# A change to a kernel

A Trainium2 kernel in Tile for eight cores. Each change is traced through the code before it is run; then its result is given, and at the end why.

## The inputs

From the reference program:

~~~python
kernel_name = 'mk_flamingo_gated_d2_seqx_r8_74a391'
~~~

The reference program's inputs, by name, type and shape, before any split over the cores:

~~~text
x: bfloat16 [8, 128, 128]
ctx_1024: bfloat16 [8, 120, 128]
g_xattn: bfloat16 [2]
g_ffn: bfloat16 [2]
L0_xattn_ln_gamma: bfloat16 [128]
L0_xattn_ln_beta: bfloat16 [128]
L0_xattn_w_q: bfloat16 [128, 1024]
L0_xattn_w_kv: bfloat16 [128, 2048]
L0_xattn_w_out: bfloat16 [1024, 128]
L0_xattn_b_out: bfloat16 [128]
L0_xattn_gate: bfloat16 [1]
L0_ffn_gate_w: bfloat16 [128, 8]
L0_ffn_gate_b: bfloat16 [8]
L0_ffn_w1: bfloat16 [8, 128, 256]
L0_ffn_b1: bfloat16 [8, 256]
L0_ffn_w2: bfloat16 [8, 256, 128]
L0_ffn_b2: bfloat16 [8, 128]
L1_xattn_Wq: bfloat16 [128, 128]
L1_xattn_bq: bfloat16 [128]
L1_xattn_Wk: bfloat16 [128, 128]
L1_xattn_bk: bfloat16 [128]
L1_xattn_Wv: bfloat16 [128, 128]
L1_xattn_bv: bfloat16 [128]
L1_ffn_Wr1: bfloat16 [128, 32]
L1_ffn_br1: bfloat16 [32]
L1_ffn_Wr2: bfloat16 [32, 8]
L1_ffn_br2: bfloat16 [8]
L1_ffn_Ws1: bfloat16 [128, 512]
L1_ffn_bs1: bfloat16 [512]
L1_ffn_Ws2: bfloat16 [512, 128]
L1_ffn_bs2: bfloat16 [128]
L1_ffn_We1: bfloat16 [8, 128, 512]
L1_ffn_be1: bfloat16 [8, 512]
L1_ffn_We2: bfloat16 [8, 512, 128]
L1_ffn_be2: bfloat16 [8, 128]
~~~

## The kernel

This version passes the check below.

~~~python
import concourse.bass as bass
from concourse import mybir
from concourse.libnrt import (
    PhysicalAddress,
    get_dma_mask_from_physical,
    logical_to_physical_core_id,
)
from concourse.masks import make_identity
ALL8 = ("core_a", "core_b", "hbm")
BF = mybir.dt.bfloat16
F32 = mybir.dt.float32
ACT = mybir.ActivationFunctionType
ALU = mybir.AluOpType
AX = mybir.AxisListType
EPS = 1e-5
def input_shard_spec():
    return {"x": (ALL8, None, None), "ctx_1024": (ALL8, None, None)}
def gather_and_store(tc, out, mine, landing):
    nc = tc.nc
    with tc.collective(replica_groups=[list(range(8))], shared_outs=[landing[:]], sems=1) as cc:
        (recv,) = cc.sems
        for arm in tc.SwitchCoreId([mybir.EngineType.Pool]):
            rank = arm.logical % 8
            base = arm.logical - rank
            phys = [logical_to_physical_core_id(base + r, arm.node_id_4, trn_type="TRN2") for r in range(8)]
            root = phys[0]
            if rank == 0:
                total = 2 * sum(bin(get_dma_mask_from_physical(p, root)).count("1") for p in phys[1:])
                cc.wait_entry_barrier(synchronizes=[landing[:]])
                cc.wait_inc(recv, total, acquire=[landing[:]])
            else:
                pa = PhysicalAddress.from_phys(root, node_id=arm.node_id_4)
                for h in range(2):
                    cc.remote_dma(
                        landing[:, rank - 1, h * 128:(h + 1) * 128], mine[h * 64:(h + 1) * 64, :],
                        remote_sem=recv, pid=pa.pnc, routing_id=pa.rid,
                        dma_engine_mask=get_dma_mask_from_physical(arm.pa.phys, root),
                    )
        for h, eng in enumerate((nc.sync, nc.scalar)):
            eng.dma_start(out=out[0, :, :].rearrange("(i h) c -> h i c", h=2)[h], in_=mine[h * 64:(h + 1) * 64, :])
        nc.sync.dma_start(out=out[1:8, :, :].rearrange("r (i h) c -> i r (h c)", h=2), in_=landing[:])
def kernel(tc, ins, outs):
    nc = tc.nc
    with (
        tc.tile_pool(name="w", bufs=1) as W,
        tc.tile_pool(name="ps", bufs=1, space=bass.MemoryType.PSUM) as PS,
    ):
        E = mybir.EngineType
        with tc.manual_schedule(engines={E.PE, E.Activation, E.DVE, E.Pool, E.SP}):
            mine, landing = layers(tc, ins, W, PS)
        gather_and_store(tc, outs[0], mine, landing)
def layers(tc, ins, W, PS):
    nc = tc.nc
    V, S, PE, G = nc.vector, nc.scalar, nc.tensor, nc.gpsimd
    def w(shape, name, dt=BF):
        return W.tile(shape, dt, name=name, tag=name)
    def bank(i, name, shape=(128, 512), dt=F32):
        return PS.tile(list(shape), dt, name=name, tag=f"b{i}")
    col = lambda ap: ap.rearrange("(p o) -> p o", o=1)
    row = lambda ap: ap.rearrange("(o n) -> o n", o=1)
    xin = w([128, 128], "xin")
    x0 = w([128, 128], "x0", F32)
    order = w([128, 128], "order")
    ctx = w([120, 128], "ctx")
    wq = w([128, 1024], "wq")
    wkv = w([128, 2048], "wkv")
    wo = w([128, 8, 128], "wo")
    gw = w([128, 8], "gw")
    w1 = w([128, 8, 256], "w1")
    w2 = w([128, 8, 2, 128], "w2")
    aq = w([128, 128], "aq")
    ak = w([128, 128], "ak")
    av = w([128, 128], "av")
    wr1 = w([128, 128], "wr1")
    wr2 = w([128, 8], "wr2")
    ws1 = w([128, 512], "ws1")
    ws2 = w([128, 4, 128], "ws2")
    we1 = w([128, 8, 512], "we1")
    we2 = w([128, 8, 4, 128], "we2")
    cols = w([128, 4], "cols")
    br1 = w([128, 1], "br1")
    b1 = w([128, 256], "b1")
    be1 = w([128, 512], "be1")
    rows = w([1, 8 + 8 + 8 + 128 * 2], "rows")
    b2 = w([128, 128], "b2")
    be2 = w([128, 128], "be2")
    zero = w([128, 256], "zero")
    ones = w([128, 128], "ones")
    ident = w([128, 128], "ident")
    eps128 = w([128, 1], "eps128", F32)
    epst2 = w([128, 1], "epst2", F32)
    landing = w([64, 7, 256], "landing")
    vaug = w([120, 16, 65], "vaug")
    wfB = w([128, 128], "wfB")
    v1 = w([120, 129], "v1")
    nc.sync.dma_start(out=xin[:], in_=ins["x"][0])
    nc.scalar.dma_start(out=ctx[:], in_=ins["ctx_1024"][0])
    nc.gpsimd.dma_start(out=cols[:, 0:1], in_=col(ins["L0_xattn_ln_gamma"][:]))
    nc.gpsimd.dma_start(out=cols[:, 1:2], in_=col(ins["L0_xattn_ln_beta"][:]))
    V.memset(zero[:], 0.0)
    V.memset(ones[:], 1.0)
    V.memset(eps128[:], EPS * 128 * 128)
    V.memset(epst2[:], EPS * EPS)
    V.memset(vaug[:, :, 64:65], 1.0)
    V.memset(v1[:, 128:129], 1.0)
    V.memset(wr1[:], 0.0)
    V.memset(wr2[:], 0.0)
    V.memset(br1[:], 0.0)
    V.memset(br1[32:33, :], 1.0)
    V.memset(wfB[:], 0.0)
    wkv_in, wq_in = ins["L0_xattn_w_kv"], ins["L0_xattn_w_q"]
    nc.sync.dma_start(out=wkv[:, 0:512], in_=wkv_in[:, 0:512])
    nc.scalar.dma_start(out=wq[:, 0:512], in_=wq_in[:, 0:512])
    nc.sync.dma_start(out=wkv[:, 512:1024], in_=wkv_in[:, 512:1024])
    nc.sync.dma_start(out=wq[:, 512:1024], in_=wq_in[:, 512:1024])
    nc.sync.dma_start(out=wkv[:, 1024:2048], in_=wkv_in[:, 1024:2048])
    S.preload_act_table_set("natural_log_exp_and_others")
    make_identity(nc, ident[:])
    G.tensor_copy(order[:].rearrange("t (h i) -> t h i", h=2), ident[:].rearrange("t (i h) -> t h i", h=2))
    nc.gpsimd.dma_start(out=rows[:, 0:2], in_=row(ins["g_xattn"][:]))
    nc.gpsimd.dma_start(out=rows[:, 2:4], in_=row(ins["g_ffn"][:]))
    nc.gpsimd.dma_start(out=rows[:, 4:5], in_=row(ins["L0_xattn_gate"][:]))
    nc.gpsimd.dma_start(out=rows[:, 24:152], in_=row(ins["L0_xattn_b_out"][:]))
    G.memset(b1[:], 0.0)
    G.memset(b2[:], 0.0)
    nc.gpsimd.dma_start(out=b1[0:8, :], in_=ins["L0_ffn_b1"][:])
    nc.gpsimd.dma_start(out=gw[:], in_=ins["L0_ffn_gate_w"][:])
    nc.gpsimd.dma_start(out=rows[:, 8:16], in_=row(ins["L0_ffn_gate_b"][:]))
    nc.gpsimd.dma_start(out=cols[:, 3:4], in_=col(ins["L1_xattn_bk"][:]))
    nc.gpsimd.dma_start(out=b2[0:8, :], in_=ins["L0_ffn_b2"][:])
    nc.gpsimd.dma_start(out=cols[:, 2:3], in_=col(ins["L1_xattn_bq"][:]))
    nc.gpsimd.dma_start(out=rows[:, 152:280], in_=row(ins["L1_xattn_bv"][:]))
    G.memset(be1[:], 0.0)
    G.memset(be2[:], 0.0)
    nc.gpsimd.dma_start(out=be1[0:8, :], in_=ins["L1_ffn_be1"][:])
    nc.gpsimd.dma_start(out=be1[8:9, :], in_=row(ins["L1_ffn_bs1"][:]))
    nc.gpsimd.dma_start(out=wr1[:, 0:32], in_=ins["L1_ffn_Wr1"][:])
    nc.gpsimd.dma_start(out=wr2[0:32, :], in_=ins["L1_ffn_Wr2"][:])
    nc.gpsimd.dma_start(out=br1[0:32, :], in_=col(ins["L1_ffn_br1"][:]))
    nc.gpsimd.dma_start(out=wr2[32:33, :], in_=row(ins["L1_ffn_br2"][:]))
    nc.gpsimd.dma_start(out=be2[0:8, :], in_=ins["L1_ffn_be2"][:])
    nc.gpsimd.dma_start(out=be2[8:9, :], in_=row(ins["L1_ffn_bs2"][:]))
    G.memset(ws1[0:1, 0:1], 0.0)
    G.memset(landing[:], 0.0)
    nc.sync.dma_start(out=wo[:], in_=ins["L0_xattn_w_out"].rearrange("(t p) c -> p t c", p=128))
    nc.sync.dma_start(out=ak[:], in_=ins["L1_xattn_Wk"][:])
    nc.sync.dma_start(out=aq[:], in_=ins["L1_xattn_Wq"][:])
    nc.sync.dma_start(out=w1[:], in_=ins["L0_ffn_w1"].rearrange("e c h -> c e h"))
    nc.sync.dma_start(out=w2[:], in_=ins["L0_ffn_w2"].rearrange("e (p j) c -> p e (j c)", j=2))
    nc.sync.dma_start(out=av[:], in_=ins["L1_xattn_Wv"][:])
    nc.sync.dma_start(out=ws1[:], in_=ins["L1_ffn_Ws1"][:])
    nc.sync.dma_start(out=we1[:], in_=ins["L1_ffn_We1"].rearrange("e c h -> c e h"))
    nc.sync.dma_start(out=ws2[:], in_=ins["L1_ffn_Ws2"].rearrange("(p j) c -> p (j c)", j=4))
    nc.sync.dma_start(out=we2[:], in_=ins["L1_ffn_We2"].rearrange("e (p j) c -> p e (j c)", j=4))
    one1 = ones[0:1, :]
    dm = bank(7, "dm")
    def idle(n, cols_=256, t=dm):
        for _ in range(n):
            PE.matmul(t[:, 0:cols_], zero[:, 0:128], zero[:, 0:cols_], start=True, stop=True)
    def ln_stats(x, name):
        st = w([128, 6], name + "_st", F32)
        V.bn_stats(st[:], x)
        mv = w([128, 2], name + "_mv", F32)
        V.bn_aggr(mv[:], st[:])
        return mv
    def ln_apply(x, mv, rs, name, cols_=None):
        xn = w([128, 128], name + "_xn")
        V.tensor_scalar(xn[:], x, mv[:, 0:1], rs[:], ALU.subtract, ALU.mult)
        tp = bank(0, name + "_tp", (128, 128), BF)
        PE.transpose(tp[:], xn[:], (cols_ or ident)[:])
        return tp
    def ln_center(x, tot, name, b):
        sq = w([128, 128], name + "_sq")
        ss = w([128, 1], name + "_ss", F32)
        S.activation(sq[:], x[:], ACT.Square, accum_out=ss[:])
        nd = w([128, 1], name + "_nd", F32)
        V.scalar_tensor_tensor(nd[:], tot[:], tot[:], eps128[:], ALU.mult, ALU.subtract, reverse1=True)
        xc = w([128, 128], name + "_xc")
        V.tensor_scalar(xc[:], x[:], 128.0, tot[:], ALU.mult, ALU.subtract)
        tp = bank(b, name + "_tp", (128, 128), BF)
        PE.transpose(tp[:], xc[:], ident[:])
        xcT = w([128, 128], name + "_xcT")
        V.tensor_copy(xcT[:], tp[:])
        return xcT, ss, nd
    def ln_scale(xcT, ss, nd, name, b):
        lv = w([128, 1], name + "_lv", F32)
        S.activation(lv[:], ss[:], ACT.Ln, scale=128.0, bias=nd[:])
        rs = w([128, 1], name + "_rs")
        S.activation(rs[:], lv[:], ACT.Exp, scale=-0.5)
        R = bank(b, name + "_R", (128, 128))
        PE.matmul(R[:], rs[:].to_broadcast([128, 128]), ident[:], start=True, stop=True)
        xT = w([128, 128], name + "_xT")
        V.tensor_tensor(xT[:], xcT[:], R[:], ALU.mult)
        return xT
    idle(11)
    mv = ln_stats(xin[:], "ln0")
    ctp = bank(6, "ctp", (128, 120), BF)
    PE.transpose(ctp[:], ctx[:], ident[0:120, 0:120])
    ctxT = w([128, 120], "ctxT")
    V.tensor_copy(ctxT[:], ctp[:])
    lv = w([128, 1], "lv0", F32)
    S.activation(lv[:], mv[:, 1:2], ACT.Ln, scale=1.0 + EPS, bias=epst2[:])
    rs = w([128, 1], "rs0", F32)
    S.activation(rs[:], lv[:], ACT.Exp, scale=-0.5)
    xp = bank(5, "xp", (128, 128))
    PE.matmul(xp[:], order[:], xin[:], start=True, stop=True)
    sum0 = w([128, 1], "sum0", F32)
    S.activation(x0[:], xp[:], ACT.Copy, accum_out=sum0[:])
    idle(2)
    kT = w([128, 8, 120], "kT")
    qT = w([128, 8, 128], "qT")
    kps = [bank(1, "kp0"), bank(2, "kp1")]
    def k_mm(t):
        for j in range(4):
            p = 4 * t + j
            PE.matmul(kps[t][:, j * 120:(j + 1) * 120], wkv[:, p * 128:(p + 1) * 128], ctxT[:], start=True, stop=True)
    def k_copy(t):
        S.copy(kT[:, 4 * t:4 * t + 4, :], kps[t][:, 0:480].rearrange("p (j k) -> p j k", k=120))
    k_mm(0)
    tp = ln_apply(xin[:], mv, rs, "ln0", order)
    k_copy(0)
    k_mm(1)
    xT = w([128, 128], "xT0")
    V.tensor_scalar(xT[:], tp[:], cols[:, 0:1], cols[:, 1:2], ALU.mult, ALU.add)
    qps = []
    for i in range(4):
        qp = bank(3 + i, f"qp{i}")
        qps.append(qp)
        for j in range(2):
            p = 2 * i + j
            PE.matmul(qp[:, j * 128:(j + 1) * 128], wq[:, p * 128:(p + 1) * 128], xT[:], start=True, stop=True)
    def q_copy(i, copy):
        copy(qT[:, 2 * i:2 * i + 2, :], qps[i][:, 0:256].rearrange("p (j k) -> p j k", k=128))
    k_copy(1)
    q_copy(0, V.tensor_copy)
    q_copy(1, S.copy)
    q_copy(2, V.tensor_copy)
    mean0 = w([128, 1], "mean0", F32)
    V.tensor_scalar(mean0[:], sum0[:], 1.0 / 128, None, ALU.mult)
    q_copy(3, S.copy)
    sps = {}
    nmax = w([128, 4, 4], "nmax")
    pT = w([120, 4, 512], "pT")
    half = [slice(0, 64), slice(64, 128)]
    def s_mm(t, b):
        for par in range(2):
            sps[2 * t + par] = bank(b[par], f"sp{2 * t + par}")
        for j in range(4):
            for par in range(2):
                r = half[par]
                PE.matmul(sps[2 * t + par][:, j * 120:(j + 1) * 120], qT[r, 4 * t + j, :], kT[r, 4 * t + j, :], start=True, stop=True)
    def s_max(g):
        V.tensor_reduce(nmax[:, g, :], sps[g][:, 0:480].rearrange("p (j k) -> p j k", k=120), AX.X, ALU.max, negate=True)
    vps = {}
    def v_mm(t, b):
        vps[t] = bank(b, f"vp{t}")
        PE.matmul(vps[t][0:120, :], ctxT[:], wkv[:, 1024 + 512 * t:1536 + 512 * t], start=True, stop=True)
    def v_copy(t):
        S.copy(vaug[:, 8 * t:8 * t + 8, 0:64], vps[t][0:120, :].rearrange("p (h d) -> p h d", d=64))
    sts = {}
    def st_mm(t, b):
        for par in range(2):
            sts[2 * t + par] = bank(b[par], f"st{2 * t + par}")
        for j in range(4):
            for par in range(2):
                r = half[par]
                PE.matmul(sts[2 * t + par][0:120, j * 128:(j + 1) * 128], kT[r, 4 * t + j, :], qT[r, 4 * t + j, :],
                          start=(j == 0), stop=False, skip_group_check=True)
    def inject(g):
        for j in range(4):
            PE.matmul(sts[g][0:120, j * 128:(j + 1) * 128], nmax[:, g, j:j + 1].to_broadcast([128, 120]), ident[:],
                      start=False, stop=(j == 3), skip_group_check=True)
        S.activation(pT[:, g, :], sts[g][0:120, :], ACT.Exp, scale=0.125)
    ops = {}
    def av_mm(g, b):
        t, par = g // 2, g % 2
        ops[g] = bank(b, f"op{g}")
        for j in range(4):
            h = 2 * (4 * t + j) + par
            PE.matmul(ops[g][:, j * 65:(j + 1) * 65], pT[:, g, j * 128:(j + 1) * 128], vaug[:, h, :], start=True, stop=True)
    oN = w([128, 8, 2, 64], "oN")
    rds = {}
    def o_rec(g):
        rds[g] = w([128, 4], f"rd{g}", F32)
        V.reciprocal(rds[g][:], ops[g][:, 0:260].rearrange("p (j d) -> p j d", d=65)[:, :, 64])
    def o_mul(g):
        t, par = g // 2, g % 2
        V.tensor_tensor(oN[:, 4 * t:4 * t + 4, par, :], ops[g][:, 0:260].rearrange("p (j d) -> p j d", d=65)[:, :, 0:64],
                        rds[g][:].rearrange("p (j o) -> p j o", o=1).to_broadcast([128, 4, 64]), ALU.mult)
    oT = w([128, 8, 128], "oT")
    def o_tr(p0, n, b, copy):
        otp = bank(b, f"otp{p0}", (128, n * 128), BF)
        for j in range(n):
            PE.transpose(otp[:, j * 128:(j + 1) * 128], oN[:, p0 + j, :, :].rearrange("p a d -> p (a d)"), ident[:])
        copy(oT[:, p0:p0 + n, :], otp[:].rearrange("p (j k) -> p j k", k=128))
    v_mm(0, 7)
    v_copy(0)
    s_mm(0, (1, 0))
    s_max(0)
    v_mm(1, 3)
    v_copy(1)
    s_mm(1, (5, 2))
    s_max(1)
    st_mm(0, (6, 7))
    inject(0)
    s_max(2)
    inject(1)
    s_max(3)
    x0c = w([128, 128], "x0c", F32)
    V.tensor_scalar(x0c[:], x0[:], mean0[:], None, ALU.subtract)
    st_mm(1, (1, 0))
    inject(2)
    av_mm(0, 4)
    o_rec(0)
    inject(3)
    o_mul(0)
    av_mm(1, 3)
    o_rec(1)
    o_mul(1)
    dmB = bank(6, "dmB")
    idle(2, 256, dmB)
    zp = bank(7, "zp")
    PE.matmul(zp[:, 128:133], one1, rows[:, 0:5], start=True, stop=True)
    ge = w([128, 5], "ge", F32)
    S.activation(ge[:], zp[:, 128:133], ACT.Exp, scale=2.0)
    av_mm(2, 5)
    o_rec(2)
    av_mm(3, 2)
    o_mul(2)
    o_rec(3)
    V.tensor_scalar(ge[:], ge[:], 1.0, None, ALU.add)
    idle(1, 256, dmB)
    o_tr(0, 4, 6, S.copy)
    o_mul(3)
    gr = w([128, 5], "gr", F32)
    V.reciprocal(gr[:], ge[:])
    PE.matmul(zp[:, 0:128], one1, rows[:, 24:152], start=True, stop=False)
    o_tr(6, 2, 3, S.copy)
    o_tr(4, 2, 0, V.tensor_copy)
    gt = w([128, 5], "gt", F32)
    V.tensor_scalar(gt[:], gr[:], -2.0, 1.0, ALU.mult, ALU.add)
    for p in range(4):
        PE.matmul(zp[:, 0:128], oT[:, p, :], wo[:, p, :], start=False, stop=False)
    g0 = w([128, 1], "g0", F32)
    V.tensor_tensor(g0[:], gt[:, 0:1], gt[:, 4:5], ALU.mult)
    hg = w([128, 1], "hg", F32)
    V.tensor_scalar(hg[:], gt[:, 3:4], 0.5, None, ALU.mult)
    for p in range(4, 8):
        PE.matmul(zp[:, 0:128], oT[:, p, :], wo[:, p, :], start=False, stop=(p == 7))
    x1 = w([128, 128], "x1", F32)
    sum1 = w([128, 1], "sum1", F32)
    V.scalar_tensor_tensor(x1[:], zp[:, 0:128], g0[:], x0c[:], ALU.mult, ALU.add, accum_out=sum1[:])
    c1 = bank(3, "c1")
    PE.matmul(c1[:, 0:120], ak[:], ctxT[:], start=True, stop=True)
    PE.matmul(c1[:, 128:256], aq[:], ident[:], start=True, stop=True)
    w1v = w1[:].rearrange("c e (p j) -> c e j p", j=2)
    b1v = b1[:].rearrange("e (p j) -> e j p", j=2)
    def pick(e):
        return ident[:, e:e + 1].to_broadcast([128, 128])
    hps = [bank((1, 2, 4, 5)[b], f"hp{b}") for b in range(4)]
    for b in range(4):
        for i in range(4):
            e, j = 2 * b + i // 2, i % 2
            PE.matmul(hps[b][:, i * 128:(i + 1) * 128], b1v[:, j, :], pick(e), start=(i == 0), stop=False, skip_group_check=True)
    xT1 = ln_scale(*ln_center(x1, sum1, "ln1", 0), "ln1", 6)
    k1T = w([128, 120], "k1T")
    S.activation(k1T[:], c1[:, 0:120], ACT.Identity, bias=cols[:, 3:4])
    aqT = w([128, 128], "aqT")
    S.copy(aqT[:], c1[:, 128:256])
    lg = bank(0, "lg")
    PE.matmul(lg[:, 0:8], one1, rows[:, 8:16], start=True, stop=False)
    PE.matmul(lg[:, 0:8], xT1[:], gw[:], start=False, stop=True)
    h0 = w([128, 4, 512], "h0")
    nm = w([128, 1], "nm", F32)
    V.tensor_reduce(nm[:], lg[:, 0:8], AX.X, ALU.max, negate=True)
    m8 = w([128, 8], "m8", F32)
    V.max(m8[:], lg[:, 0:8])
    ee = w([128, 8], "ee", F32)
    es = w([128, 1], "es", F32)
    we = w([128, 8], "we", F32)
    def f0_main(b):
        for i in range(4):
            e, j = 2 * b + i // 2, i % 2
            PE.matmul(hps[b][:, i * 128:(i + 1) * 128], w1v[:, e, j, :], xT1[:], start=False, stop=(i == 3), skip_group_check=True)
    y0 = {}
    def f0_yb(t, es_):
        for i, e in enumerate(es_):
            y0[e] = t[:, i * 128:(i + 1) * 128]
            PE.matmul(y0[e], pick(e), b2[:], start=(i == 0), stop=False, skip_group_check=True)
    def f0_y(e):
        for j in range(2):
            k = 2 * (e % 2) + j
            PE.matmul(y0[e], h0[:, e // 2, k * 128:(k + 1) * 128], w2[:, e, j, :], start=False, stop=(j == 1), skip_group_check=True)
    def f0_step(acc, e):
        nxt = w([128, 128], f"acc{e}", F32)
        V.scalar_tensor_tensor(nxt[:], y0[e], we[:, e:e + 1], acc[:], ALU.mult, ALU.add)
        return nxt
    for b in range(4):
        f0_main(b)
    V.tensor_scalar(h0[:, 0, :], hps[0][:], 0.0, None, ALU.max)
    S.activation(ee[:], lg[:, 0:8], ACT.Exp, bias=nm[:], accum_out=es[:])
    S.activation(h0[:, 1, :], hps[1][:], ACT.Relu)
    rr = w([128, 1], "rr", F32)
    V.reciprocal(rr[:], es[:])
    V.scalar_tensor_tensor(we[:], lg[:, 0:8], m8[:, 1:2], ee[:], ALU.is_ge, ALU.mult)
    V.tensor_scalar(we[:], we[:], rr[:], gt[:, 2:3], ALU.mult, ALU.mult)
    S.activation(h0[:, 2, :], hps[2][:], ACT.Relu)
    S.activation(h0[:, 3, :], hps[3][:], ACT.Relu)
    f0_yb(bank(6, "y01"), (0, 1))
    f0_y(0)
    f0_y(1)
    f0_yb(bank(3, "y23"), (2, 3))
    f0_y(2)
    f0_y(3)
    accA = f0_step(x1, 0)
    accB = w([128, 128], "acc1", F32)
    V.tensor_scalar(accB[:], y0[1], we[:, 1:2], None, ALU.mult)
    accA = f0_step(accA, 2)
    accB = f0_step(accB, 3)
    f0_yb(bank(1, "y45"), (4, 5))
    f0_y(4)
    f0_y(5)
    f0_yb(bank(7, "y6"), (6,))
    f0_yb(bank(0, "y7"), (7,))
    f0_y(7)
    f0_y(6)
    ysc = w([128, 3, 128], "ysc")
    for e in (4, 5, 6):
        S.mul(ysc[:, e - 4, :], y0[e], we[:, e:e + 1])
    accA = f0_step(accA, 7)
    accM = w([128, 128], "accM", F32)
    V.tensor_tensor(accM[:], accA[:], accB[:], ALU.add)
    zs = bank(2, "zs")
    for e in (4, 5, 6):
        PE.matmul(zs[:, 0:128], ident[:], ysc[:, e - 4, :], start=(e == 4), stop=(e == 6))
    x2 = w([128, 128], "x2", F32)
    sum2 = w([128, 1], "sum2", F32)
    V.scalar_tensor_tensor(x2[:], zs[:, 0:128], 1.0, accM[:], ALU.mult, ALU.add, accum_out=sum2[:])
    c2 = bank(4, "c2")
    PE.matmul(c2[:, 0:120], aqT[:], k1T[:], start=True, stop=True)
    PE.matmul(c2[0:1, 128:248], cols[:, 2:3], k1T[:], start=True, stop=True)
    PE.matmul(c2[0:120, 256:384], ones[0:1, 0:120], rows[:, 152:280], start=True, stop=False)
    PE.matmul(c2[0:120, 256:384], ctxT[:], av[:], start=False, stop=True)
    we1v = we1[:].rearrange("c e (p j) -> c e j p", j=4)
    ws1v = ws1[:].rearrange("c (p j) -> c j p", j=4)
    be1v = be1[:].rearrange("e (p j) -> e j p", j=4)
    hqs = {}
    def f1_bias(e, b):
        hqs[e] = bank(b, f"hq{e}")
        for j in range(4):
            PE.matmul(hqs[e][:, j * 128:(j + 1) * 128], be1v[:, j, :], pick(e), start=(j == 0), stop=False, skip_group_check=True)
    gk = w([128, 120], "gk")
    S.copy(gk[:], c2[:, 0:120])
    bk = w([1, 120], "bk")
    S.copy(bk[:], c2[0:1, 128:248])
    ws2g = w([128, 4, 128], "ws2g")
    G.tensor_scalar(ws2g[:], ws2[:], gt[:, 3:4], None, ALU.mult)
    s1 = bank(6, "s1")
    s1t = bank(3, "s1t")
    f1_bias(8, 5)
    f1_bias(0, 1)
    idle(2, 256, bank(7, "dm2"))
    xT2 = ln_scale(*ln_center(x2, sum2, "ln2", 0), "ln2", 7)
    S.mul(v1[:, 0:128], c2[0:120, 256:384], gt[0:120, 1:2])
    PE.matmul(s1[:, 0:120], one1, bk[:], start=True, stop=False)
    PE.matmul(s1t[0:120, 0:128], bk[:], one1, start=True, stop=False)
    f1_bias(1, 2)
    PE.matmul(s1[:, 0:120], xT2[:], gk[:], start=False, stop=True)
    PE.matmul(s1t[0:120, 0:128], gk[:], xT2[:], start=False, stop=False)
    f1_bias(2, 4)
    f1_bias(3, 7)
    nm1 = w([128, 1], "nm1")
    V.tensor_reduce(nm1[:], s1[:, 0:120], AX.X, ALU.max, negate=True)
    PE.matmul(s1t[0:120, 0:128], nm1[:].to_broadcast([128, 120]), ident[:], start=False, stop=True)
    p1 = w([120, 128], "p1")
    S.activation(p1[:], s1t[0:120, 0:128], ACT.Exp, scale=float(128 ** -0.5))
    f1_bias(4, 6)
    o1 = bank(0, "o1")
    PE.matmul(o1[:, 0:129], p1[:], v1[:], start=True, stop=True)
    rd1 = w([128, 1], "rd1", F32)
    V.reciprocal(rd1[:], o1[:, 128:129])
    x3 = w([128, 128], "x3", F32)
    sum3 = w([128, 1], "sum3", F32)
    V.scalar_tensor_tensor(x3[:], o1[:, 0:128], rd1[:], x2[:], ALU.mult, ALU.add, accum_out=sum3[:])
    idle(6, 256, bank(3, "dm3"))
    xT3 = ln_scale(*ln_center(x3, sum3, "ln3", 3), "ln3", 0)
    f1_bias(5, 3)
    h1 = w([128, 9, 512], "h1")
    def f1_main(e):
        for j in range(4):
            lw = we1v[:, e, j, :] if e < 8 else ws1v[:, j, :]
            PE.matmul(hqs[e][:, j * 128:(j + 1) * 128], lw, xT3[:], start=False, stop=(j == 3), skip_group_check=True)
    def silu(e):
        S.activation(h1[:, e, :], hqs[e][:], ACT.Silu)
    yq = {}
    def f1_y(e, t, i, start):
        yq[e] = t[:, i * 128:(i + 1) * 128]
        for j in range(4):
            rw = we2[:, e, j, :] if e < 8 else ws2g[:, j, :]
            PE.matmul(yq[e], h1[:, e, j * 128:(j + 1) * 128], rw, start=(start and j == 0), stop=(j == 3), skip_group_check=True)
    V.tensor_copy(wfB[:, 8:9], gt[:, 3:4])
    r1 = bank(0, "r1")
    PE.matmul(r1[:, 0:128], wr1[:], xT3[:], start=True, stop=True)
    f1_main(8)
    silu(8)
    r1s = w([128, 128], "r1s")
    V.tensor_scalar(r1s[:], r1[:, 0:128], br1[:], 0.0, ALU.add, ALU.max)
    f1_main(0)
    silu(0)
    l1 = bank(0, "l1")
    PE.matmul(l1[:, 0:8], r1s[:], wr2[:], start=True, stop=True)
    lr = l1[:, 0:8]
    n8 = w([128, 8], "n8", F32)
    V.max(n8[:], lr)
    d8 = w([128, 8], "d8", F32)
    V.tensor_scalar(d8[:], n8[:], n8[:, 0:1], None, ALU.subtract)
    f1_main(1)
    t8 = w([128, 8], "t8", F32)
    S.activation(t8[:], d8[:], ACT.Tanh, scale=0.5)
    silu(1)
    f1_main(2)
    silu(2)
    mh = w([128, 8], "mh", F32)
    V.tensor_scalar(mh[:], lr, n8[:, 1:2], hg[:], ALU.is_ge, ALU.mult)
    sg = w([128, 8], "sg", F32)
    V.tensor_scalar(sg[:], lr, n8[:, 0:1], 2.0, ALU.is_ge, ALU.mult)
    ms = w([128, 8], "ms", F32)
    V.scalar_tensor_tensor(ms[:], sg[:], -1.0, mh[:], ALU.add, ALU.mult)
    dn8 = w([128, 8], "dn8", F32)
    V.tensor_scalar(dn8[:], t8[:], -1.0, 1.0, ALU.mult, ALU.add)
    rd8 = w([128, 8], "rd8", F32)
    V.reciprocal(rd8[:], dn8[:])
    e8 = w([128, 8], "e8", F32)
    s8 = w([128, 1], "s8", F32)
    V.scalar_tensor_tensor(e8[:], t8[:], 1.0, rd8[:], ALU.add, ALU.mult, accum_out=s8[:])
    rs8 = w([128, 1], "rs8", F32)
    V.reciprocal(rs8[:], s8[:])
    dg = w([128, 1], "dg", F32)
    V.scalar_tensor_tensor(dg[:], e8[:, 0:1], e8[:, 1:2], rs8[:], ALU.subtract, ALU.mult)
    f1_main(3)
    silu(3)
    ya = bank(5, "ya")
    f1_y(0 + 8, ya, 0, True)
    f1_main(4)
    th = w([128, 1], "th", F32)
    S.activation(th[:], dg[:], ACT.Tanh, scale=0.25)
    silu(4)
    f1_bias(6, 1)
    f1_main(6)
    f1_y(0, ya, 1, False)
    wf = w([128, 8], "wf", F32)
    V.scalar_tensor_tensor(wf[:], ms[:], th[:], mh[:], ALU.mult, ALU.add)
    accB = w([128, 128], "accB0", F32)
    V.scalar_tensor_tensor(accB[:], yq[0], wf[:, 0:1], x3[:], ALU.mult, ALU.add)
    V.tensor_copy(wfB[:, 0:8], wf[:])
    f1_main(5)
    silu(5)
    def step(acc, e, name):
        nxt = w([128, 128], name, F32)
        V.scalar_tensor_tensor(nxt[:], yq[e], wf[:, e:e + 1], acc[:], ALU.mult, ALU.add)
        return nxt
    yb = bank(4, "yb")
    f1_y(1, yb, 0, True)
    f1_y(2, yb, 1, False)
    wfT = bank(0, "wfT", (128, 128), BF)
    PE.transpose(wfT[:], wfB[:], ident[:])
    f1_bias(7, 2)
    f1_main(7)
    wfTs = w([128, 128], "wfTs")
    silu(6)
    silu(7)
    accA = w([128, 128], "accA1", F32)
    V.tensor_scalar(accA[:], yq[1], wf[:, 1:2], mean0[:], ALU.mult, ALU.add)
    V.tensor_copy(wfTs[:], wfT[:])
    accB = step(accB, 2, "accB2")
    PE.matmul(yq[8], wfTs[:], be2[:], start=False, stop=True, skip_group_check=True)
    f1_y(3, bank(7, "y3"), 0, True)
    acc8 = w([128, 128], "acc8", F32)
    V.tensor_tensor(acc8[:], yq[8], accA[:], ALU.add)
    accB = step(accB, 3, "accB3")
    f1_y(4, bank(6, "y4"), 0, True)
    accA = step(acc8, 4, "accA4")
    f1_y(5, bank(3, "y5"), 0, True)
    accB = step(accB, 5, "accB5")
    f1_y(6, bank(1, "y6x"), 0, True)
    accA = step(accA, 6, "accA6")
    tot = w([128, 128], "tot", F32)
    V.tensor_tensor(tot[:], accA[:], accB[:], ALU.add)
    f1_y(7, bank(2, "y7x"), 0, True)
    mine = w([128, 128], "mine")
    V.scalar_tensor_tensor(mine[:], yq[7], wf[:, 7:8], tot[:], ALU.mult, ALU.add)
    return mine, landing
~~~

## The check

Each version is built for the chip and then run in the instruction-level simulator with its race detector on. The run must end, and the outputs must be finite and agree with the reference within bounds. A version can fail by a data race, a semaphore race, a deadlock, NaN or inf, wrong values, a read of memory that it has not written, or a refusal by the build. The simulator fills memory that was never written with NaN and refuses most reads of bytes that still belong to an earlier tile. Tile gives a tile its slot at its first write; tiles of one tag take their slots in the order in which the code first writes them, while other ready work may be reordered; a deadlock over slots is found when the kernel is built. The race detector takes semaphore waits and drains, with what follows from them, as order. Queue order serves between TensorE's matmuls and transposes, except in the row-tile case below; on another engine it does not order a compute instruction's write after an earlier compute instruction's read, whatever the distance. It also counts as data races, when nothing orders them, two engines on one PSUM bank and 32-partition quadrant, reads included; two matmuls from different row tiles of one tiling mode into one bank and quadrant; and two Pool instructions in which different Q7 cores both read or both write the same 16 partitions, the cores being counted from each operand's start partition. A wait on an engine's compute instruction covers its earlier compute instructions. Most reads of SBUF or PSUM bytes last written under another tensor's name are refused, padding included.

## Change 1, to the kernel above

~~~diff
--- before.py
+++ after.py
@@ -235,20 +235,24 @@
     q_copy(0, V.tensor_copy)
     q_copy(1, S.copy)
     q_copy(2, V.tensor_copy)
-    mean0 = w([128, 1], "mean0", F32)
-    V.tensor_scalar(mean0[:], sum0[:], 1.0 / 128, None, ALU.mult)
+    nmean0 = w([128, 1], "nmean0", F32)
+    V.tensor_scalar(nmean0[:], sum0[:], -1.0 / 128, None, ALU.mult)
     q_copy(3, S.copy)
     sps = {}
     nmax = w([128, 4, 4], "nmax")
     pT = w([120, 4, 512], "pT")
     half = [slice(0, 64), slice(64, 128)]
+    def both(t):
+        for lp in range(2):
+            for par in range(2):
+                for i in range(2):
+                    a = par ^ i
+                    yield 2 * t + i, 2 * lp + a, 2 * (2 * t + i) + lp, half[a]
     def s_mm(t, b):
-        for par in range(2):
-            sps[2 * t + par] = bank(b[par], f"sp{2 * t + par}")
-        for j in range(4):
-            for par in range(2):
-                r = half[par]
-                PE.matmul(sps[2 * t + par][:, j * 120:(j + 1) * 120], qT[r, 4 * t + j, :], kT[r, 4 * t + j, :], start=True, stop=True)
+        for i in range(2):
+            sps[2 * t + i] = bank(b[i], f"sp{2 * t + i}")
+        for g, s, p, r in both(t):
+            PE.matmul(sps[g][:, s * 120:(s + 1) * 120], qT[r, p, :], kT[r, p, :], start=True, stop=True)
     def s_max(g):
         V.tensor_reduce(nmax[:, g, :], sps[g][:, 0:480].rearrange("p (j k) -> p j k", k=120), AX.X, ALU.max, negate=True)
     vps = {}
@@ -259,40 +263,55 @@
         S.copy(vaug[:, 8 * t:8 * t + 8, 0:64], vps[t][0:120, :].rearrange("p (h d) -> p h d", d=64))
     sts = {}
     def st_mm(t, b):
-        for par in range(2):
-            sts[2 * t + par] = bank(b[par], f"st{2 * t + par}")
-        for j in range(4):
-            for par in range(2):
-                r = half[par]
-                PE.matmul(sts[2 * t + par][0:120, j * 128:(j + 1) * 128], kT[r, 4 * t + j, :], qT[r, 4 * t + j, :],
-                          start=(j == 0), stop=False, skip_group_check=True)
+        for i in range(2):
+            sts[2 * t + i] = bank(b[i], f"st{2 * t + i}")
+        seen = set()
+        for g, s, p, r in both(t):
+            PE.matmul(sts[g][0:120, s * 128:(s + 1) * 128], kT[r, p, :], qT[r, p, :],
+                      start=(g not in seen), stop=False, skip_group_check=True)
+            seen.add(g)
     def inject(g):
         for j in range(4):
             PE.matmul(sts[g][0:120, j * 128:(j + 1) * 128], nmax[:, g, j:j + 1].to_broadcast([128, 120]), ident[:],
                       start=False, stop=(j == 3), skip_group_check=True)
         S.activation(pT[:, g, :], sts[g][0:120, :], ACT.Exp, scale=0.125)
     ops = {}
+    rds = {}
+    oT = w([128, 8, 128], "oT")
+    oN = w([128, 3, 4, 64], "oN")
     def av_mm(g, b):
-        t, par = g // 2, g % 2
         ops[g] = bank(b, f"op{g}")
         for j in range(4):
-            h = 2 * (4 * t + j) + par
-            PE.matmul(ops[g][:, j * 65:(j + 1) * 65], pT[:, g, j * 128:(j + 1) * 128], vaug[:, h, :], start=True, stop=True)
-    oN = w([128, 8, 2, 64], "oN")
-    rds = {}
+            PE.matmul(ops[g][:, j * 65:(j + 1) * 65], pT[:, g, j * 128:(j + 1) * 128], vaug[:, 4 * g + j, :], start=True, stop=True)
     def o_rec(g):
         rds[g] = w([128, 4], f"rd{g}", F32)
         V.reciprocal(rds[g][:], ops[g][:, 0:260].rearrange("p (j d) -> p j d", d=65)[:, :, 64])
     def o_mul(g):
-        t, par = g // 2, g % 2
-        V.tensor_tensor(oN[:, 4 * t:4 * t + 4, par, :], ops[g][:, 0:260].rearrange("p (j d) -> p j d", d=65)[:, :, 0:64],
+        V.tensor_tensor(oN[:, g, :, :], ops[g][:, 0:260].rearrange("p (j d) -> p j d", d=65)[:, :, 0:64],
                         rds[g][:].rearrange("p (j o) -> p j o", o=1).to_broadcast([128, 4, 64]), ALU.mult)
-    oT = w([128, 8, 128], "oT")
-    def o_tr(p0, n, b, copy):
-        otp = bank(b, f"otp{p0}", (128, n * 128), BF)
-        for j in range(n):
-            PE.transpose(otp[:, j * 128:(j + 1) * 128], oN[:, p0 + j, :, :].rearrange("p a d -> p (a d)"), ident[:])
-        copy(oT[:, p0:p0 + n, :], otp[:].rearrange("p (j k) -> p j k", k=128))
+    def o_tr(gs, b):
+        otp = bank(b, f"otp{gs[0]}", (128, len(gs) * 256), BF)
+        for i, g in enumerate(gs):
+            for lp in range(2):
+                PE.transpose(otp[:, (2 * i + lp) * 128:(2 * i + lp + 1) * 128],
+                             oN[:, g, 2 * lp:2 * lp + 2, :].rearrange("p a d -> p (a d)"), ident[:])
+        S.copy(oT[:, 2 * gs[0]:2 * gs[-1] + 2, :].rearrange("p a k -> p (a k)"), otp[:])
+    def o3_mm(b):
+        ops[3] = bank(b, "op3")
+        dps = bank(6, "dps")
+        for par in range(2):
+            PE.matmul(dps[half[par], 0:256].rearrange("p (l k) -> p l k", l=2), ones[0:120, 0:64],
+                      pT[:, 3, :].rearrange("p (l a k) -> p l a k", l=2, a=2)[:, :, par, :], start=True, stop=True)
+        for lp in range(2):
+            for par in range(2):
+                PE.matmul(ops[3][half[par], lp * 128:(lp + 1) * 128], vaug[:, 12 + 2 * lp + par, 0:64],
+                          pT[:, 3, (2 * lp + par) * 128:(2 * lp + par + 1) * 128], start=True, stop=True)
+        rds[3] = w([128, 256], "rd3", F32)
+        V.reciprocal(rds[3][:], dps[:, 0:256])
+    def o3_mul():
+        V.tensor_tensor(oT[:, 6:8, :].rearrange("p a k -> p (a k)"), ops[3][:, 0:256], rds[3][:], ALU.mult)
+    def z_mm(p):
+        PE.matmul(zp[:, 0:128], oT[:, p, :], wo[:, p, :], start=False, stop=(p == 7))
     v_mm(0, 7)
     v_copy(0)
     s_mm(0, (1, 0))
@@ -306,47 +325,40 @@
     s_max(2)
     inject(1)
     s_max(3)
-    x0c = w([128, 128], "x0c", F32)
-    V.tensor_scalar(x0c[:], x0[:], mean0[:], None, ALU.subtract)
     st_mm(1, (1, 0))
     inject(2)
     av_mm(0, 4)
     o_rec(0)
+    o_mul(0)
     inject(3)
-    o_mul(0)
     av_mm(1, 3)
     o_rec(1)
     o_mul(1)
-    dmB = bank(6, "dmB")
-    idle(2, 256, dmB)
+    av_mm(2, 5)
     zp = bank(7, "zp")
     PE.matmul(zp[:, 128:133], one1, rows[:, 0:5], start=True, stop=True)
     ge = w([128, 5], "ge", F32)
     S.activation(ge[:], zp[:, 128:133], ACT.Exp, scale=2.0)
-    av_mm(2, 5)
+    x0c = w([128, 128], "x0c", F32)
+    S.activation(x0c[:], x0[:], ACT.Identity, bias=nmean0[:])
     o_rec(2)
-    av_mm(3, 2)
+    V.tensor_scalar(ge[:], ge[:], 1.0, None, ALU.add)
     o_mul(2)
-    o_rec(3)
-    V.tensor_scalar(ge[:], ge[:], 1.0, None, ALU.add)
-    idle(1, 256, dmB)
-    o_tr(0, 4, 6, S.copy)
-    o_mul(3)
+    PE.matmul(zp[:, 0:128], one1, rows[:, 24:152], start=True, stop=False)
+    o3_mm(2)
+    o_tr((0, 1), 1)
+    o_tr((2,), 0)
     gr = w([128, 5], "gr", F32)
     V.reciprocal(gr[:], ge[:])
-    PE.matmul(zp[:, 0:128], one1, rows[:, 24:152], start=True, stop=False)
-    o_tr(6, 2, 3, S.copy)
-    o_tr(4, 2, 0, V.tensor_copy)
+    o3_mul()
+    for p in range(8):
+        z_mm(p)
     gt = w([128, 5], "gt", F32)
     V.tensor_scalar(gt[:], gr[:], -2.0, 1.0, ALU.mult, ALU.add)
-    for p in range(4):
-        PE.matmul(zp[:, 0:128], oT[:, p, :], wo[:, p, :], start=False, stop=False)
     g0 = w([128, 1], "g0", F32)
     V.tensor_tensor(g0[:], gt[:, 0:1], gt[:, 4:5], ALU.mult)
     hg = w([128, 1], "hg", F32)
     V.tensor_scalar(hg[:], gt[:, 3:4], 0.5, None, ALU.mult)
-    for p in range(4, 8):
-        PE.matmul(zp[:, 0:128], oT[:, p, :], wo[:, p, :], start=False, stop=(p == 7))
     x1 = w([128, 128], "x1", F32)
     sum1 = w([128, 1], "sum1", F32)
     V.scalar_tensor_tensor(x1[:], zp[:, 0:128], g0[:], x0c[:], ALU.mult, ALU.add, accum_out=sum1[:])
@@ -570,7 +582,7 @@
     silu(6)
     silu(7)
     accA = w([128, 128], "accA1", F32)
-    V.tensor_scalar(accA[:], yq[1], wf[:, 1:2], mean0[:], ALU.mult, ALU.add)
+    V.tensor_scalar(accA[:], yq[1], wf[:, 1:2], nmean0[:], ALU.mult, ALU.subtract)
     V.tensor_copy(wfTs[:], wfT[:])
     accB = step(accB, 2, "accB2")
     PE.matmul(yq[8], wfTs[:], be2[:], start=False, stop=True, skip_group_check=True)
~~~

### Trace

1. The diff, hunk by hunk.
 - `mean0` becomes `nmean0` with scale `-1.0 / 128`.
 - `both(t)` is new. `s_mm` and `st_mm` iterate over it, writing `sps[g]` and `sts[g]` in the banks passed in `b`.
 - `av_mm` reads `vaug[:, 4 * g + j, :]`. `oN` shrinks to `[128, 3, 4, 64]`. `o_tr` takes groups instead of pairs.
 - `o3_mm` and `o3_mul` are new (tags b2 and b6, tile `rd3`), as is `z_mm`.
 - The call sequence changes: the `dmB` idles go, `x0c` moves to ScalarE, and `o_tr` uses banks 1 and 0.
 - `accA1` subtracts `nmean0`.

2. `nmean0`: does the sign come out right? `x0c` is `Identity(x0 + nmean0)`, which is x0 minus the mean. `accA1` is `yq*wf - nmean0`, which adds the mean back. `nmean0` is written by `V.tensor_scalar(nmean0[:], sum0[:], ...)` before either read, under that name. No use of `mean0` remains. This closes.

3. `both(0)` by hand, as (g, s, p, rows).
 - lp=0, par=0: i=0 gives a=0, (0, 0, 0, 0:64). i=1 gives a=1, (1, 1, 2, 64:128).
 - lp=0, par=1: i=0 gives a=1, (0, 1, 0, 64:128). i=1 gives a=0, (1, 0, 2, 0:64).
 - lp=1: (0, 2, 1, 0:64), (1, 3, 3, 64:128), (0, 3, 1, 64:128), (1, 2, 3, 0:64).
 - Every s from 0 to 3 is written once per group, so `s_max` reads 480 written columns. The head is 2p + a = 4g + s, matching `vaug[:, 4 * g + j, :]`. For `both(1)`, p runs from 4 to 7. Indexing closes.

4. Which banks receive which row tiles? `s_mm(0, (1, 0))` puts g=0 in bank 1 and g=1 in bank 0. The operands start at partition 0 or 64 with K=64, so these are two row tiles of the 64-row mode.
 - Before the change, `sps[2 * t + par]` used `half[par]`, so each bank saw one row tile only.
 - Now matmul 1, (g=0, rows 0:64), writes bank 1 columns 0:120 on all 128 partitions. Matmul 3, (g=0, rows 64:128), writes bank 1 columns 120:240 on the same four quadrants.
 - Bank 0 likewise gets matmul 2 from rows 64:128 and matmul 4 from rows 0:64.

5. Does anything order matmul 1 before matmul 3? The question is whether a semaphore wait on PE sits between them that follows from matmul 1.
 - The operands of matmul 3 are `qT[64:128, 0, :]` and `kT[64:128, 0, :]`, filled by the same `q_copy(0)` and `k_copy(0)` instructions that filled matmul 1's. Matmul 2 may wait for `q_copy(1)`, a ScalarE copy that depends on `qps[1]`, not on matmul 1.
 - No evacuation of `sps[0]` lies between them; `s_max(0)` follows all eight matmuls. Matmul 2 carries no wait that follows from matmul 1, so a chain 1 to 2 to 3 through queue order does not order matmul 3 after matmul 1.
 - The check gives TensorE queue order except between two matmuls from different row tiles of one tiling mode in one bank and quadrant, which it names as a race. The Trainium skill's PSUM page reports that such writes raise a collision on hardware and leaves the synchronisation to software. The code prints no wait.
 - The alternation `a = par ^ i` separates banks only for adjacent matmuls; matmuls 1 and 3 still meet in bank 1. The suspicion does not close: it is a race in `s_mm(0)`, the first call.

6. The same holds in `s_mm(1, (5, 2))` for banks 5 and 2, and in `st_mm(0, (6, 7))` for banks 6 and 7. In `st_mm` the first matmul of each g has `start=True` and the other row tile's matmul in that bank has `start=False`. The `start` clear must therefore precede a matmul from another row tile, again with no wait. `inject` uses K=128, which is not a matter of the same tiling mode.

7. `o3_mm`: is the partition placement legal? `dps[half[par], 0:256]` has M=64 at start partitions 0 and 64: column tiles with different quadrants, K=120 at row 0. The moving operand has 2 × 128 = 256 columns of `pT[:, 3, :]`, and `ones[0:120, 0:64]` is filled with 1.0.
 - `ops[3][half[par], lp*128...]` uses heads 12 + 2lp + par, with row par*64 + d, matching the layout of `oT[:, 6:8, :]`.
 - The second `start=True` in a quadrant clears bits, not data, and no later matmul accumulates onto the first columns. Column tiles of different quadrants do not meet. This closes.

8. `o3_mul` reads `ops[3]` from PSUM and `rds[3]` from SBUF, so one PSUM tensor input. `rd3` is 256 columns, written in full by the reciprocal of `dps[:, 0:256]`. Legal on VectorE.

9. Slots: tag b6 goes `st0`, `dps`, then `ln1_R`. b2 goes `sp3`, `op3`, `hp1`. b1 goes `st2`, `otp0`, `hp0`. b0 goes `st3`, `otp2`, `ln1_tp`. Each former tile is last read by an instruction written earlier (`inject` exponentials, `s_max(3)`, the reciprocal of `dps`, the copies of `o_tr`, `o3_mul`), so no slot cycle appears.

10. `o_tr((0, 1), 1)` writes 4 × 128 bf16 columns, 1 KiB, and copies to `oT[:, 0:4, :]`; `o_tr((2,), 0)` fills `oT[:, 4:6, :]`; `o3_mul` fills 6:8. `z_mm` reads all eight pairs, with `stop` at p=7. The zp group starts with the bias matmul after the exponential has read columns 128:133. Values are consistent.

11. Weighing: arithmetic, indexing and slots hold up. The one fault is the mixing of row tiles 0 and 64 in one PSUM bank and quadrant, first in bank 1 between the first and third matmuls of `s_mm(0)`. It is present on every schedule, since no wait separates the two. The forecast is a refusal by the race detector.

Verdict before the run: it fails with a data race (chance of passing: 10 in 100).

### Result

The version failed with a data race.

~~~text
concourse.bass_interp.WorkerRaceCondition: Worker process crashed during simulation: 1 (exit code 1), 2 (exit code 1), 3 (exit code 1), 4 (exit code 1), 5 (exit code 1), 6 (exit code 1), 7 (exit code 1), 8 (exit code 1)
Worker 1 raised bass_rust.PsumBankConflict: PSUM bank conflict (core 0): PE WRITE(sp0_273) and the earlier PE WRITE(sp0_273) both use PSUM bank 3, partitions 0-31, and nothing orders them: the earlier instruction is PE instruction #68 and engine PE is only synchronized with PE instructions through #56. PSUM collision: two Tensor Engine matmuls from different row tiles (stationary operands at SBUF partitions 0 and 64, tiling mode 64x128) write the same PSUM bank quadrant (partitions 0-127 and 0-127) without ordering. The PE array runs different row tiles of one tiling mode concurrently; on trn2 [cut]
Prior Instruction I-275 :  PE Matmult wait:S[Activation_88]>=4 out=[dt.float32@sp0_273_set:[[512, 128], [1, 120]]] in=[dt.bfloat16@kT_228_set:[[960, 64], [1, 120]], dt.bfloat16@qT_229_set:[[1024, 64], [1, 128]]] start_tensor_calc=True stop_tensor_calc=True tile_size=(64, 128) tile_position=(0, 0) ldweights=False  layer=timed_kernel
Current Instruction I-277 :  PE Matmult out=[dt.float32@sp0_273_set+120:[[512, 128], [1, 120]]] in=[dt.bfloat16@kT_228_set+61440:[[960, 64], [1, 120]], dt.bfloat16@qT_229_set+65536:[[1024, 64], [1, 128]]] start_tensor_calc=True stop_tensor_calc=True tile_size=(64, 128) tile_position=(64, 0) ldweights=False  layer=timed_kernel
Prior Instruction Traceback:
File "kernel.py", line 50, in kernel
mine, landing = layers(tc, ins, W, PS)
File "kernel.py", line 317, in layers
s_mm(0, (1, 0))
File "kernel.py", line 255, in s_mm
PE.matmul(sps[g][:, s * 120:(s + 1) * 120], qT[r, p, :], kT[r, p, :], start=True, stop=True)
~~~

## Trying a fix

Step 5 found it: I-275 at tile_position (0, 0) and I-277 at (64, 0) both write sp0. `a = par ^ i` mixes the rows, also in `st_mm`. Repair: one row half per bank, heads regrouped where `inject` writes `pT`. The message is cut after "on trn2".

~~~diff
--- before.py
+++ after.py
@@ -244,9 +244,7 @@
     half = [slice(0, 64), slice(64, 128)]
     def both(t):
-        for lp in range(2):
+        for j in range(4):
             for par in range(2):
-                for i in range(2):
-                    a = par ^ i
-                    yield 2 * t + i, 2 * lp + a, 2 * (2 * t + i) + lp, half[a]
+                yield 2 * t + par, j, 4 * t + j, half[par]
     def s_mm(t, b):
         for i in range(2):
@@ -275,5 +273,7 @@
             PE.matmul(sts[g][0:120, j * 128:(j + 1) * 128], nmax[:, g, j:j + 1].to_broadcast([128, 120]), ident[:],
                       start=False, stop=(j == 3), skip_group_check=True)
-        S.activation(pT[:, g, :], sts[g][0:120, :], ACT.Exp, scale=0.125)
+        t, par = g // 2, g % 2
+        pv = pT[:, 2 * t:2 * t + 2, :].rearrange("p g c -> p (g c)").rearrange("p (j a k) -> p j a k", a=2, k=128)
+        S.activation(pv[:, :, par, :], sts[g][0:120, :].rearrange("p (j k) -> p j k", k=128), ACT.Exp, scale=0.125)
     ops = {}
     rds = {}
~~~

Each score bank now receives one row half. Slot j of bank 2t + par holds head 8t + 2j + par, and the exponential puts it at that head's place in `pT`, so `4 * g + j` and `o3_mm` stay right. `nmax` keeps bank order on both sides. Every `av_mm` now needs both exponentials of its t; both are written earlier. The risks are the interleaved view and a fault in the column-tiled `o3_mm` that the race hid. Chance of passing: 86 in 100.

The patched version passed the check.

The pass confirms that one row half per bank clears both `s_mm` and `st_mm`, and that the interleaved `pT` view keeps the values within bounds; neither hunk was run alone, and the patched version was not run on a chip. The patch cures the fault. It gives up the mixed score banks: `av_mm(0, 4)` could start from `inject(0)` alone and now needs `inject(1)` too, and `av_mm(2, 5)` needs `inject(3)`.

## Why change 1 failed

The rule is stated by the check and by the Trainium skill's PSUM page: queue order does not serve between row tiles of one tiling mode that write one bank and quadrant. Before the change, `sps[2 * t + par]` and `sts[2 * t + par]` with `r = half[par]` gave each bank a single row tile.

A run on a chip could be harmed: the PSUM page measured error 1004 for such writes at four or more fp32 columns per matmul, and I-275 and I-277 write 120 each. Whether these two overlap in time on a chip was not run.

The trace in hindsight. Step 5 decided it, and the first run stopped at the pair of matmuls that it names. Steps 4 and 5 name banks by tag index (bank 1, 0); the message's physical bank is 3, a naming difference only.

Step 9's conclusion of no slot cycle holds: both the failing and the patched version were built and reached simulation.

Step 6 leaves out `st_mm(1, (1, 0))`, which mixes the row tiles in the same way on tags b1 and b0. The fault in `st_mm` never showed in a run of its own, since the first run stopped in `s_mm(0)`; the patched version lacks it. `o3_mm`, `o3_mul`, `o_tr` and `z_mm` stand in the patched version as the change wrote them, so the pass bears out steps 7, 8 and 10.

To carry over. When a change regroups matmuls that use only some row groups of the array (K=64 here), list for each PSUM bank and quadrant which operand start partitions write it. Two row tiles of one tiling mode there need a wait that follows from the earlier matmul, or an explicit drain, between them, or banks or quadrants of their own; alternation in issue order is not enough.
